# Weighted neighbour aggregation on a graph, then thirty normalized FFN steps

A Trainium2 kernel in raw Bass, and a series of changes to it. Each change is traced through the code, then its result is given.

The kernel normalizes the rows of `x`, stores them in `ln1_dram`, gathers source rows by Pool's indirect DMA, and lets the tensor engine sum them into node windows with one-hot matrices. After the self and neighbour products it runs 30 FFN steps over `NG` groups of five row tiles, as a software pipeline that `ffn_slots` unrolls into a prologue, a loop and a tail. In each step a group passes through `tanh_rows`, `sum_u`, `silu_rows`, `high_part`, `low_part`, `transposes`, `evict`, `products` and `next_rows`, spread over the scalar, vector, Pool and tensor engines. Within these steps all order between engines comes from hand-written semaphores whose awaited values are computed from the running group number k = `it * NG + g`. `NG` is 5: the assert on `RING * C` keeps `NT` at or below 28, and the five-banks-back wait in `products` agrees with `z_bank` from one step to the next only when `NG * NP` is a multiple of `ZB`.

## The inputs

The reference program's inputs, by name, type and shape:

~~~text
x: float32 [3125, 256]
src: int32 [50000]
dst: int32 [50000]
edge_weight: float32 [50000]
L0_gnn_W_self: float32 [256, 256]
L0_gnn_W_neigh: float32 [256, 256]
L0_gnn_bias: float32 [256]
L0_ffn_ln_w: float32 [256]
L0_ffn_ln_b: float32 [256]
L0_ffn_W: float32 [256, 256]
L0_ffn_b: float32 [256]
~~~

## The kernel

This version passes the check below.

~~~python
from contextlib import ExitStack
import concourse.bass as bass
from concourse import mybir
F32 = mybir.dt.float32
F16 = mybir.dt.float16
I32 = mybir.dt.int32
ALU = mybir.AluOpType
ACT = mybir.ActivationFunctionType
AX_X = mybir.AxisListType.X
def gnn_ffn_kernel(nc, x, src, dst, edge_weight, w_self, w_neigh, gnn_bias, ln_w, ln_b, w_ffn, b_ffn, out):
    N, C = x.shape
    E = src.shape[0]
    STEPS = 30
    LN_EPS = 1e-5
    EPS_WSUM = 1e-8
    EPS_NORM = 1e-12
    Y_SCALE = 100.0
    P = 125
    NT = N // P
    PT = 128
    KC = C // 128
    GT = 5
    NG = NT // GT
    W = 64
    W_SHIFT = 6
    EG = 256
    RQ = 98
    GROUPS = 2 * RQ
    LAST = E - (GROUPS - 1) * EG
    SPAN = N + W
    RING = 28
    RG = RING // 2
    SEG = 4
    SEGS = RING // SEG
    BODIES = GROUPS // RG
    assert N == NT * P and NT == NG * GT and C == 256 and 0 < LAST <= EG and E >= EG
    assert NT * KC * P <= RING * C and GROUPS % RG == 0 and RING % SEG == 0 and 1 << W_SHIFT == W
    ln1_dram = nc.dram_tensor("ln1_scratch", [N, C], F32, kind="Internal").ap()
    with ExitStack() as ctx:
        def sb(name, shape, dt=F32):
            return ctx.enter_context(nc.sbuf_tensor(name, shape, dt))
        def sem(name):
            return ctx.enter_context(nc.semaphore(name))
        x_sb = sb("x_sb", [P, NT, C])
        y_sb = sb("y_sb", [P, NT, C])
        work = sb("work", [P, NT, C])
        gath = sb("gath", [128, RING, C])
        hT = gath[:, :, :].rearrange("p r c -> p (r c)").bitcast(F16)[:, 0:NT * KC * 2 * PT].rearrange(
            "p (t k s n) -> p t k s n", t=NT, k=KC, s=2)[:, :, :, :, 0:P]
        lnT = sb("lnT", [128, 2, KC, P])
        numT = sb("numT", [128, KC + 1, SPAN])
        h16 = numT[0:P, :, :].rearrange("p a c -> p (a c)").bitcast(F16)[:, 0:NT * 2 * C].rearrange(
            "p (s t c) -> p s t c", t=NT, s=2)
        iota_f = sb("iota_f", [128, SPAN])
        small_i = sb("small_i", [128, 2, EG], I32)
        rows_w = sb("rows_w", [128, 2, EG])
        rows_d = sb("rows_d", [128, 2, EG])
        rows_s = sb("rows_s", [128, 2, EG])
        src_i = sb("src_i", [128, 2, EG], I32)
        tab_cols = sb("tab_cols", [128, 4])
        tab_max = sb("tab_max", [128, 2])
        tab_int = sb("tab_int", [128, 2], I32)
        tab = sb("tab", [1, GROUPS, 2], I32)
        dstT = sb("dstT", [128, GROUPS + 1, 2])
        wT = sb("wT", [128, GROUPS + 1, 2])
        srcT = sb("srcT", [128, GROUPS * 2 + RING], I32)
        idx = sb("idx", [128, RING], I32)
        onehot = sb("onehot", [128, 2, 2, W])
        ident = sb("ident", [128, 128])
        ident16 = sb("ident16", [128, 128], F16)
        ones = sb("ones", [128, 128])
        w_raw = sb("w_raw", [128, 3, KC, C])
        w_fold = sb("w_fold", [128, KC, C])
        wT_all = sb("wT_all", [128, 4, KC, C])
        w16 = sb("w16", [128, 2, KC, C], F16)
        rowmean = sb("rowmean", [128, KC])
        lnw_bc = sb("lnw_bc", [128, C])
        bias_bc = sb("bias_bc", [P, C])
        bff_bc = sb("bff_bc", [P, C])
        lnb_col = sb("lnb_col", [128, KC])
        lnb_mat = sb("lnb_mat", [128, KC, P])
        st = sb("st", [P, NT, 6])
        mv = sb("mv", [P, NT, 2])
        rstd = sb("rstd", [P, NT])
        ssq = sb("ssq", [P, NT])
        sd = sb("sd", [P, NT])
        mhalf = sb("mhalf", [P, GT])
        var_step = sb("var_step", [P, NG, 4, GT])
        ZB = 5
        psA = ctx.enter_context(nc.psum_tensor("psA", [128, 3, 512], F32))
        psB = ctx.enter_context(nc.psum_tensor("psB", [128, ZB, 512], F32))
        s_dst = sem("dst_loaded")
        s_src = sem("src_loaded")
        s_wts = sem("edge_weights_loaded")
        s_x = [sem(f"x_loaded_{g}") for g in range(NG)]
        s_par = sem("parameters_loaded")
        s_ident = sem("ident_made")
        s_cst = sem("constants_made")
        s_dve = sem("vector_chain")
        s_act = sem("scalar_chain")
        s_tabT = sem("table_transposed")
        s_tabE = sem("table_evicted")
        s_stat0 = sem("x_stats_ready")
        s_ln1 = sem("ln1_made")
        s_ln1w = sem("ln1_in_dram")
        s_wTt = sem("weights_transposed")
        s_wTe = sem("weights_evicted")
        s_fold = sem("weights_folded")
        s_bff = sem("ffn_bias_product")
        s_xT = sem("ln1_transposed")
        s_xTe = sem("ln1T_evicted")
        s_self = sem("self_product")
        s_selfe = sem("self_evicted")
        s_idx = sem("indices_ready")
        s_g = [sem(f"gathered_{r}") for r in range(RING)]
        s_oh = sem("onehot_ready")
        s_go = sem("gathers_go")
        s_win = sem("window_product")
        s_num = sem("window_added")
        s_pad = sem("padding_made")
        s_xoh = sem("extra_onehot_ready")
        s_xwin = sem("extra_window_product")
        s_xnum = sem("extra_window_added")
        s_neigh = sem("neigh_ready")
        s_np = sem("neigh_product")
        s_gsum = sem("gnn_row_summed")
        s_ss = sem("row_squares_summed")
        s_var = sem("x_variance_ready")
        s_sd = sem("deviation_ready")
        s_rec = sem("x_rstd_ready")
        s_y = sem("rows_ready")
        s_tanh = sem("tanh_ready")
        s_u = [sem(f"u_ready_{g}") for g in range(NG)]
        s_silu = sem("silu_ready")
        s_w16 = sem("split_weights_ready")
        s_hi = [sem(f"high_part_ready_{g}") for g in range(NG)]
        s_lo = sem("low_part_ready")
        s_bn = sem("stats_ready")
        s_rstd = sem("rstd_ready")
        s_dev = sem("variance_chain")
        s_vare = sem("variance_ready")
        s_pool = sem("pool_chain")
        s_hT = sem("h_transposed")
        s_hTe = sem("hT_evicted")
        s_z = sem("ffn_product")
        s_res = sem("result_ready")
        s_out = sem("out_written")
        block = ctx.enter_context(nc.Block())
        x_dram = x.rearrange("(t p) c -> p t c", p=P)
        ln1_out = ln1_dram.rearrange("(t p) c -> p t c", p=P)
        out_dram = out.rearrange("(t p) c -> p t c", p=P)
        psT = psA[:, :, :].rearrange("p b c -> p (b c)").bitcast(F16).rearrange("p (m n) -> p m n", n=PT)
        PAIRS = [(0, 2), (2, 4), (4, 5)]
        NP = len(PAIRS)
        HI_ON_ACT = (0, 2)
        U_ON_POOL = (1, 3)
        K_END = STEPS * NG
        LAG = 4
        def rows_of(g):
            return slice(g * GT, (g + 1) * GT)
        def z_bank(g, n):
            return (g * NP + n) % ZB
        def before(k, g, d, start, end):
            if end and g - d >= 0:
                return None
            if start and g - d < 0:
                return None
            return k - d, (g - d) % NG
        def ffn_slots(eng, slot):
            for g in range(NG):
                slot(g, g, True, False)
            with eng.Fori(1, STEPS) as it:
                for g in range(NG):
                    slot(it * NG + g, g, False, False)
            for g in range(LAG):
                slot(K_END + g, g, False, True)
        def load_edges(eng, table, tile, s):
            full = table[0:RQ * EG].rearrange("(r k) -> r k", k=EG)
            eng.dma_start(tile[0:RQ, 0, :], full).then_inc(s, 16)
            rest = table[RQ * EG:(GROUPS - 1) * EG].rearrange("(r k) -> r k", k=EG)
            eng.dma_start(tile[0:RQ - 1, 1, :], rest).then_inc(s, 16)
            tail = table[(GROUPS - 1) * EG:E].rearrange("(a k) -> a k", a=1)
            eng.dma_start(tile[RQ - 1:RQ, 1, 0:LAST], tail).then_inc(s, 16)
        def fill_edges(eng, table, tile, s):
            fill = table[E - (EG - LAST):E].rearrange("(a k) -> a k", a=1)
            eng.dma_start(tile[RQ - 1:RQ, 1, LAST:EG], fill).then_inc(s, 16)
        @block.sync
        def _(sp):
            load_edges(sp, dst, small_i, s_dst)
            fill_edges(sp, dst, small_i, s_dst)
            for g in range(NG):
                sp.dma_start(x_sb[:, g * GT:(g + 1) * GT, :], x_dram[:, g * GT:(g + 1) * GT, :]).then_inc(s_x[g], 16)
            for m, w in enumerate((w_self, w_neigh, w_ffn)):
                sp.dma_start(w_raw[:, m, :, :], w.rearrange("(k p) c -> p k c", p=128)).then_inc(s_par, 16)
            sp.dma_start(lnw_bc[:], ln_w.rearrange("(a c) -> a c", a=1).broadcast_to([128, C])).then_inc(s_par, 16)
            sp.dma_start(bias_bc[:], gnn_bias.rearrange("(a c) -> a c", a=1).broadcast_to([P, C])).then_inc(s_par, 16)
            sp.dma_start(bff_bc[:], b_ffn.rearrange("(a c) -> a c", a=1).broadcast_to([P, C])).then_inc(s_par, 16)
            sp.dma_start(lnb_col[:], ln_b.rearrange("(k p) -> p k", p=128), allow_slow_non_contiguous=True).then_inc(s_par, 16)
            for g in range(NG):
                sp.wait_ge(s_ln1, (g + 1) * GT)
                sp.dma_start(ln1_out[:, g * GT:(g + 1) * GT, :], work[:, g * GT:(g + 1) * GT, :]).then_inc(s_ln1w, 16)
            for g in range(NG):
                sp.wait_ge(s_res, g + 1)
                sp.dma_start(out_dram[:, g * GT:(g + 1) * GT, :], y_sb[:, g * GT:(g + 1) * GT, :]).then_inc(s_out, 16)
            sp.wait_ge(s_out, 16 * NG)
            sp.wait_ge(s_ln1w, 16 * NG)
        @block.gpsimd
        def _(pool):
            nc.gpsimd.memset(ident[:], 0.0).then_inc(s_pool, 1)
            pool.wait_ge(s_pool, 1)
            nc.gpsimd.affine_select(out=ident[:], in_=ident[:], compare_op=ALU.not_equal, fill=1.0, base=0,
                                    pattern=[[-1, 128]], channel_multiplier=1).then_inc(s_ident, 1)
            nc.gpsimd.memset(ones[:], 1.0).then_inc(s_cst, 1)
            nc.gpsimd.iota(iota_f[:], pattern=[[1, SPAN]], base=0, channel_multiplier=0,
                           allow_small_or_imprecise_dtypes=True).then_inc(s_cst, 1)
            nc.gpsimd.memset(mhalf[:], -0.5).then_inc(s_cst, 1)
            nc.gpsimd.memset(numT[:], 0.0).then_inc(s_num, 1)
            pool.wait_ge(s_ln1w, 16 * NG)
            with pool.Fori(0, BODIES) as i:
                for seg in range(SEGS):
                    pool.wait_ge(s_idx, i * SEGS + (seg + 1))
                    pool.sem_inc(s_go, 1)
                    for r in range(seg * SEG, (seg + 1) * SEG):
                        nc.gpsimd.indirect_dma_start(
                            out=gath[:, r, :], out_offset=None, in_=ln1_dram[:, :],
                            in_offset=bass.IndirectOffsetOnAxis(ap=idx[:, r:r + 1], axis=0)).then_inc(s_g[r], 16)
            def low_part(k, g):
                pool.wait_ge(s_hi[g], k + (NG - g))
                nc.gpsimd.tensor_tensor(h16[:, 1, rows_of(g), :], work[:, rows_of(g), :], h16[:, 0, rows_of(g), :],
                                        ALU.subtract).then_inc(s_lo, 1)
            def sum_u(k, g):
                if g in U_ON_POOL:
                    pool.wait_ge(s_tanh, k + 1)
                    nc.gpsimd.tensor_tensor(work[:, rows_of(g), :], work[:, rows_of(g), :], y_sb[:, rows_of(g), :],
                                            ALU.add).then_inc(s_u[g], NG)
            def rstd_of(k, g):
                pool.wait_ge(s_vare, k + 1)
                nc.gpsimd.tensor_tensor(rstd[:, rows_of(g)], var_step[:, g, 3, :], mhalf[:, :], ALU.pow).then_inc(s_rstd, 1)
            def slot(k, g, start, end):
                if not end:
                    sum_u(k, g)
                if b := before(k, g, 1, start, end):
                    low_part(*b)
                if b := before(k, g, 2, start, end):
                    rstd_of(*b)
            pool.wait_ge(s_cst, 3)
            pool.wait_ge(s_y, NG * NP)
            ffn_slots(pool, slot)
        @block.scalar
        def _(act):
            load_edges(act, src, src_i, s_src)
            fill_edges(act, src, src_i, s_src)
            act.wait_ge(s_dve, 1)
            load_edges(act, edge_weight, rows_w, s_wts)
            for g in range(NG):
                act.wait_ge(s_var, g + 1)
                nc.scalar.activation(sd[:, g * GT:(g + 1) * GT], rstd[:, g * GT:(g + 1) * GT], ACT.Sqrt).then_inc(s_sd, 1)
            for m in range(4):
                act.wait_ge(s_wTt, m + 1)
                nc.scalar.copy(wT_all[:, m, :, :], psB[:, m % 2, 0:KC * C].rearrange("p (k c) -> p k c", k=KC)).then_inc(s_wTe, 1)
            for t in range(NT):
                act.wait_ge(s_xT, t + 1)
                if t >= 2:
                    act.wait_ge(s_self, t - 1)
                nc.scalar.copy(lnT[:, t % 2, :, :], psA[:, t % 2, 0:KC * P].rearrange("p (k n) -> p k n", k=KC)).then_inc(s_xTe, 1)
            for t in range(NT):
                act.wait_ge(s_gsum, t + 1)
                nc.scalar.activation(work[:, t, :], y_sb[:, t, :], ACT.Square, accum_out=ssq[:, t:t + 1]).then_inc(s_ss, 1)
            act.wait_ge(s_ss, NT)
            nc.scalar.activation(sd[:, :], ssq[:, :], ACT.Sqrt).then_inc(s_sd, 1)
            act.wait_ge(s_dve, 4)
            nc.scalar.activation(sd[:, :], rstd[:, :], ACT.Sqrt).then_inc(s_sd, 1)
            def evict(k, g):
                act.wait_ge(s_hT, k + 1)
                nc.scalar.copy(hT[:, rows_of(g), :, :, :].rearrange("p j k s n -> p (j k s) n"),
                               psT[:, 0:GT * KC * 2, 0:P]).then_inc(s_hTe, 1)
            def tanh_rows(k, g):
                act.wait_ge(s_y, k * NP + NP)
                nc.scalar.activation(work[:, rows_of(g), :], y_sb[:, rows_of(g), :], ACT.Tanh, scale=1.0 / Y_SCALE).then_inc(s_tanh, 1)
            def silu_rows(k, g):
                act.wait_ge(s_u[g], k + (NG - g))
                nc.scalar.activation(work[:, rows_of(g), :], work[:, rows_of(g), :], ACT.Silu, scale=1.0 / Y_SCALE).then_inc(s_silu, 1)
            def high_part(k, g):
                if g in HI_ON_ACT:
                    act.wait_ge(s_silu, k + 1)
                    nc.scalar.copy(h16[:, 0, rows_of(g), :], work[:, rows_of(g), :]).then_inc(s_hi[g], NG)
            def slot(k, g, start, end):
                if not end:
                    tanh_rows(k, g)
                if b := before(k, g, 1, start, end):
                    silu_rows(*b)
                if b := before(k, g, 3, start, end):
                    evict(*b)
                if b := before(k, g, 1, start, end):
                    high_part(*b)
            act.wait_ge(s_sd, NG + 2)
            ffn_slots(act, slot)
        @block.vector
        def _(dve):
            nc.vector.memset(rows_w[:], 0.0).then_inc(s_dve, 1)
            nc.vector.memset(srcT[:], 0).then_inc(s_tabE, 1)
            nc.vector.memset(dstT[:, GROUPS, :], 0.0).then_inc(s_pad, 1)
            nc.vector.memset(wT[:, GROUPS, :], 0.0).then_inc(s_pad, 1)
            nc.vector.memset(tab_max[:], 0.0).then_inc(s_xnum, 1)
            dve.wait_ge(s_dst, 64)
            nc.vector.tensor_copy(rows_d[0:RQ, :, :], small_i[0:RQ, :, :]).then_inc(s_tabE, 1)
            dve.wait_ge(s_tabE, 2)
            nc.vector.tensor_reduce(tab_cols[0:RQ, 0:2], rows_d[0:RQ, :, :], AX_X, ALU.min).then_inc(s_tabE, 1)
            nc.vector.tensor_reduce(tab_max[0:RQ, :], rows_d[0:RQ, :, :], AX_X, ALU.max).then_inc(s_tabE, 1)
            dve.wait_ge(s_tabE, 4)
            nc.vector.tensor_tensor(tab_int[0:RQ, :], tab_max[0:RQ, :], tab_cols[0:RQ, 0:2], ALU.subtract).then_inc(s_tabE, 1)
            for q in range(2):
                nc.vector.tensor_scalar(rows_d[0:RQ, q, :], rows_d[0:RQ, q, :], tab_cols[0:RQ, q:q + 1], None,
                                        ALU.subtract).then_inc(s_tabE, 1)
            dve.wait_ge(s_tabE, 7)
            nc.vector.tensor_scalar(small_i[0:RQ, 0, 0:2], tab_int[0:RQ, :], W_SHIFT, None,
                                    ALU.arith_shift_right).then_inc(s_tabE, 1)
            dve.wait_ge(s_tabE, 8)
            nc.vector.tensor_scalar(tab_cols[0:RQ, 2:4], small_i[0:RQ, 0, 0:2], 1.0, None, ALU.add).then_inc(s_tabE, 1)
            dve.wait_ge(s_src, 64)
            nc.vector.tensor_copy(rows_s[0:RQ, :, :], src_i[0:RQ, :, :]).then_inc(s_tabE, 1)
            def x_stats(g):
                tiles = range(g * GT, (g + 1) * GT)
                dve.wait_ge(s_x[g], 16)
                for t in tiles:
                    nc.vector.bn_stats(st[:, t, :], x_sb[:, t, :]).then_inc(s_stat0, 1)
                dve.wait_ge(s_stat0, g * 2 * GT + GT)
                for t in tiles:
                    nc.vector.bn_aggr(mv[:, t, :], st[:, t, :]).then_inc(s_stat0, 1)
                dve.wait_ge(s_stat0, (g + 1) * 2 * GT)
                nc.vector.tensor_scalar(rstd[:, g * GT:(g + 1) * GT], mv[:, g * GT:(g + 1) * GT, 1], LN_EPS, None,
                                        ALU.add).then_inc(s_var, 1)
            def x_scale(g):
                dve.wait_ge(s_sd, g + 1)
                nc.vector.reciprocal(ssq[:, g * GT:(g + 1) * GT], sd[:, g * GT:(g + 1) * GT]).then_inc(s_rec, 1)
                dve.wait_ge(s_rec, g + 1)
                for t in range(g * GT, (g + 1) * GT):
                    nc.vector.tensor_scalar(work[:, t, :], x_sb[:, t, :], mv[:, t, 0:1], ssq[:, t:t + 1],
                                            ALU.subtract, ALU.mult).then_inc(s_ln1, 1)
            x_stats(0)
            per = GROUPS * 2
            dve.wait_ge(s_tabT, 1)
            nc.vector.tensor_copy(srcT[:, 0:per].rearrange("p (g h) -> p h g", h=2),
                                  psA[:, 0, 0:per].rearrange("p (h g) -> p h g", h=2)).then_inc(s_tabE, 1)
            dve.wait_ge(s_tabT, 2)
            nc.vector.tensor_copy(dstT[:, 0:GROUPS, :].rearrange("p g h -> p h g"),
                                  psA[:, 1, 0:per].rearrange("p (h g) -> p h g", h=2)).then_inc(s_tabE, 1)
            dve.wait_ge(s_tabT, 3)
            nc.vector.tensor_copy(tab[:, :, :].rearrange("p g a -> p a g"), psB[0:1, 0, 0:2 * GROUPS].rearrange("p (a g) -> p a g", a=2)).then_inc(s_tabE, 1)
            dve.wait_ge(s_tabT, 4)
            nc.vector.tensor_copy(wT[:, 0:GROUPS, :].rearrange("p g h -> p h g"),
                                  psB[:, 1, 0:per].rearrange("p (h g) -> p h g", h=2)).then_inc(s_tabE, 1)
            dve.wait_ge(s_tabE, 14)
            for seg in range(SEGS):
                a = seg * SEG
                nc.vector.tensor_copy(idx[:, a:a + SEG], srcT[:, a:a + SEG]).then_inc(s_idx, 1)
            for g in range(NG):
                if g + 1 < NG:
                    x_stats(g + 1)
                x_scale(g)
            dve.wait_ge(s_par, 7 * 16)
            for k in range(KC):
                nc.vector.tensor_tensor(w_fold[:, k, :], w_raw[:, 2, k, :], lnw_bc[:, :], ALU.mult).then_inc(s_fold, 1)
            dve.wait_ge(s_fold, KC)
            nc.vector.tensor_reduce(rowmean[:, :], w_fold[:, :, :], AX_X, ALU.add).then_inc(s_fold, 1)
            dve.wait_ge(s_fold, KC + 1)
            nc.vector.tensor_scalar(tab_max[:, :], rowmean[:, :], 1.0 / C, None, ALU.mult).then_inc(s_fold, 1)
            dve.wait_ge(s_fold, KC + 2)
            for k in range(KC):
                nc.vector.tensor_scalar(w_fold[:, k, :], w_fold[:, k, :], tab_max[:, k:k + 1], Y_SCALE * float(C) ** 0.5,
                                        ALU.subtract, ALU.mult).then_inc(s_fold, 1)
            for k in range(KC):
                nc.vector.tensor_copy(lnb_mat[:, k, :], lnb_col[:, k:k + 1].broadcast_to([128, P])).then_inc(s_fold, 1)
            dve.wait_ge(s_wTe, 4)
            nc.vector.tensor_copy(w16[:, 0, :, :], wT_all[:, 3, :, :]).then_inc(s_w16, 1)
            dve.wait_ge(s_w16, 1)
            nc.vector.tensor_tensor(w16[:, 1, :, :], wT_all[:, 3, :, :], w16[:, 0, :, :], ALU.subtract).then_inc(s_w16, 1)
            nc.vector.tensor_copy(ident16[:, :], ident[:, :]).then_inc(s_w16, 1)
            dve.wait_ge(s_bff, 1)
            nc.vector.tensor_tensor(bff_bc[:, :], bff_bc[:, :], psB[0:P, 0, 0:C], ALU.add).then_inc(s_fold, 1)
            dve.wait_ge(s_fold, KC + 2 + 2 * KC + 1)
            nc.vector.tensor_scalar(bff_bc[:, :], bff_bc[:, :], Y_SCALE, None, ALU.mult).then_inc(s_fold, 1)
            for t in range(NT):
                dve.wait_ge(s_self, t + 1)
                nc.vector.tensor_tensor(y_sb[:, t, :], psB[0:P, (t + 1) % 2, 0:C], bias_bc[:, :], ALU.add).then_inc(s_selfe, 1)
            extra = dve.alloc_register("vector_extra_windows")
            column = dve.alloc_register("window_column")
            entry = [dve.alloc_register(f"vector_entry_{n}") for n in range(2 * RG)]
            dve.reg_mov(extra, 0)
            def make_onehot(o, g, k, s):
                for h in range(2):
                    nc.vector.tensor_scalar(o[:, h, :], iota_f[:, 0:W] if k is None else iota_f[:, bass.ds(k * W, W)],
                                            dstT[:, bass.ds(g, 1), h], wT[:, bass.ds(g, 1), h],
                                            ALU.is_equal, ALU.mult).then_inc(s, 1)
            def add_window(at, slot, s):
                cols = numT[:, :, bass.ds(at, W)]
                nc.vector.tensor_tensor(cols, cols, psB[:, slot, 0:(KC + 1) * W].rearrange("p (c w) -> p c w", w=W),
                                        ALU.add).then_inc(s, 1)
            dve.wait_ge(s_pad, 2)
            dve.wait_ge(s_cst, 3)
            make_onehot(onehot[:, 0, :, :], 0, None, s_oh)
            with dve.Fori(0, BODIES) as i:
                dve.load(entry, tab[0:1, bass.ds(i * RG, RG), :].rearrange("a g b -> a (g b)"))
                for j in range(RG):
                    g = i * RG + j
                    make_onehot(onehot[:, (j + 1) % 2, :, :], g + 1, None, s_oh)
                    dve.wait_ge(s_win, g + 1)
                    dve.wait_ge(s_num, g + 1)
                    dve.wait_ge(s_xnum, dve.snap(extra, min_val=0, max_val=GROUPS * SPAN // W) + 1)
                    add_window(dve.snap(entry[2 * j], min_val=0, max_val=N - 1), j % 2, s_num)
                    count = dve.snap(entry[2 * j + 1], min_val=1, max_val=SPAN // W)
                    with dve.If(count > 1):
                        dve.reg_add(column, entry[2 * j], W)
                        with dve.Fori(1, count) as k:
                            done = dve.snap(extra, min_val=0, max_val=GROUPS * SPAN // W)
                            make_onehot(onehot[:, j % 2, :, :], g, k, s_xoh)
                            dve.wait_ge(s_num, g + 2)
                            dve.wait_ge(s_xnum, done + 1)
                            dve.wait_ge(s_xwin, done + 1)
                            add_window(dve.snap(column, min_val=0, max_val=N - 1), j % 2, s_xnum)
                            dve.reg_add(column, column, W)
                            dve.reg_add(extra, extra, 1)
                    if j % 2:
                        a = (j // 2) * SEG
                        nc.vector.tensor_copy(idx[:, a:a + SEG],
                                              srcT[:, bass.ds((i + 1) * RING + a, SEG)]).then_inc(s_idx, 1)
            dve.wait_ge(s_idx, SEGS * (BODIES + 1))
            nc.vector.tensor_scalar(numT[:, KC, 0:N], numT[:, KC, 0:N], EPS_WSUM, None, ALU.max).then_inc(s_neigh, 1)
            dve.wait_ge(s_neigh, 1)
            nc.vector.reciprocal(numT[:, KC, 0:N], numT[:, KC, 0:N]).then_inc(s_neigh, 1)
            dve.wait_ge(s_neigh, 2)
            for k in range(KC):
                nc.vector.tensor_tensor(numT[:, k, 0:N], numT[:, k, 0:N], numT[:, KC, 0:N], ALU.mult).then_inc(s_neigh, 1)
            for t in range(NT):
                dve.wait_ge(s_np, t + 1)
                nc.vector.tensor_tensor(y_sb[:, t, :], psB[0:P, t % 2, 0:C], y_sb[:, t, :], ALU.add).then_inc(s_gsum, 1)
            dve.wait_ge(s_sd, NG + 1)
            nc.vector.tensor_scalar(rstd[:, :], sd[:, :], EPS_NORM, None, ALU.max).then_inc(s_dve, 1)
            dve.wait_ge(s_dve, 2)
            nc.vector.reciprocal(ssq[:, :], rstd[:, :]).then_inc(s_dve, 1)
            dve.wait_ge(s_dve, 3)
            for t in range(NT):
                nc.vector.scalar_tensor_tensor(out=x_sb[:, t, :], in0=y_sb[:, t, :], scalar=ssq[:, t:t + 1],
                                               in1=x_sb[:, t, :], op0=ALU.mult, op1=ALU.add).then_inc(s_neigh, 1)
            for t in range(NT):
                dve.wait_ge(s_neigh, 2 + KC + t + 1)
                nc.vector.bn_stats(st[:, t, :], x_sb[:, t, :]).then_inc(s_neigh, 1)
            dve.wait_ge(s_neigh, 2 + KC + 2 * NT)
            for t in range(NT):
                nc.vector.bn_aggr(mv[:, t, :], st[:, t, :]).then_inc(s_neigh, 1)
            dve.wait_ge(s_neigh, 2 + KC + 3 * NT)
            nc.vector.tensor_scalar(rstd[:, :], mv[:, :, 1], LN_EPS, None, ALU.add).then_inc(s_dve, 1)
            dve.wait_ge(s_sd, NG + 2)
            nc.vector.reciprocal(ssq[:, :], sd[:, :]).then_inc(s_dve, 1)
            dve.wait_ge(s_dve, 5)
            nc.vector.tensor_scalar(ssq[:, :], ssq[:, :], Y_SCALE, None, ALU.mult).then_inc(s_dve, 1)
            dve.wait_ge(s_dve, 6)
            for t in range(NT):
                ins = nc.vector.tensor_scalar(y_sb[:, t, :], x_sb[:, t, :], mv[:, t, 0:1], ssq[:, t:t + 1],
                                              ALU.subtract, ALU.mult)
                if t % GT + 1 in [b for _, b in PAIRS]:
                    ins.then_inc(s_y, 1)
            def sum_u(k, g):
                if g not in U_ON_POOL:
                    dve.wait_ge(s_tanh, k + 1)
                    nc.vector.tensor_tensor(work[:, rows_of(g), :], work[:, rows_of(g), :], y_sb[:, rows_of(g), :],
                                            ALU.add).then_inc(s_u[g], NG)
            def high_part(k, g):
                if g in HI_ON_ACT:
                    return
                dve.wait_ge(s_silu, k + 1)
                nc.vector.tensor_copy(h16[:, 0, rows_of(g), :], work[:, rows_of(g), :]).then_inc(s_hi[g], NG)
            def stats(k, g):
                dve.wait_ge(s_silu, k + 1)
                for t in range(g * GT, (g + 1) * GT):
                    nc.vector.bn_stats(st[:, t, :], work[:, t, :]).then_inc(s_bn, 1)
            def differences(k, g):
                sg = st[:, rows_of(g), :]
                dve.wait_ge(s_bn, k * GT + GT)
                nc.vector.tensor_tensor(var_step[:, g, 0, :], sg[:, :, 1], sg[:, :, 4], ALU.subtract).then_inc(s_dev, 1)
                nc.vector.scalar_tensor_tensor(out=var_step[:, g, 1, :], in0=sg[:, :, 2], scalar=C * LN_EPS, in1=sg[:, :, 5],
                                               op0=ALU.add, op1=ALU.add).then_inc(s_dev, 1)
            def square(k, g):
                dve.wait_ge(s_dev, k * 3 + 1)
                nc.vector.scalar_tensor_tensor(out=var_step[:, g, 2, :], in0=var_step[:, g, 0, :], scalar=C / 4.0, in1=var_step[:, g, 0, :],
                                               op0=ALU.mult, op1=ALU.mult).then_inc(s_dev, 1)
            def variance(k, g):
                dve.wait_ge(s_dev, k * 3 + 3)
                nc.vector.tensor_tensor(var_step[:, g, 3, :], var_step[:, g, 2, :], var_step[:, g, 1, :], ALU.add).then_inc(s_vare, 1)
            def next_rows(k, g, n):
                a, b = PAIRS[n]
                dve.wait_ge(s_z, k * NP + (n + 1))
                for j in range(a, b):
                    ins = nc.vector.scalar_tensor_tensor(
                        out=y_sb[:, g * GT + j, :], in0=psB[0:P, z_bank(g, n), (j - a) * C:(j - a + 1) * C],
                        scalar=rstd[:, g * GT + j:g * GT + j + 1], in1=bff_bc[:, :], op0=ALU.mult, op1=ALU.add)
                ins.then_inc(s_y, 1)
            def slot(k, g, start, end):
                b2, b3 = before(k, g, 2, start, end), before(k, g, LAG, start, end)
                if b2:
                    differences(*b2)
                if b3:
                    dve.wait_ge(s_rstd, b3[0] + 1)
                    next_rows(*b3, 0)
                if b2:
                    square(*b2)
                if b3:
                    next_rows(*b3, 1)
                if b2:
                    variance(*b2)
                if b3:
                    next_rows(*b3, 2)
                if not end:
                    sum_u(k, g)
                if b := before(k, g, 1, start, end):
                    high_part(*b)
                if b := before(k, g, 1, start, end):
                    stats(*b)
            ffn_slots(dve, slot)
            for g in range(NG):
                dve.wait_ge(s_y, (K_END + g + 1) * NP)
                nc.vector.scalar_tensor_tensor(out=y_sb[:, rows_of(g), :], in0=y_sb[:, rows_of(g), :], scalar=1.0 / Y_SCALE,
                                               in1=x_sb[:, rows_of(g), :], op0=ALU.mult, op1=ALU.add).then_inc(s_res, 1)
        @block.tensor
        def _(pe):
            def transpose(o, i, n):
                return nc.tensor.transpose(o, i, ident[0:n, 0:n])
            pe.wait_ge(s_ident, 1)
            pe.wait_ge(s_tabE, 10)
            for table, o, s in ((rows_s, psA[:, 0, :], None), (rows_d, psA[:, 1, :], None)):
                for h in range(2):
                    for q in range(2):
                        at = h * GROUPS + q * RQ
                        mm = transpose(o[:, at:at + RQ], table[0:RQ, q, h * 128:(h + 1) * 128], RQ)
                mm.then_inc(s_tabT, 1)
            for c in range(4):
                mm = transpose(psB[0:1, 0, c * RQ:(c + 1) * RQ], tab_cols[0:RQ, c:c + 1], RQ)
            mm.then_inc(s_tabT, 1)
            pe.wait_ge(s_wts, 48)
            for h in range(2):
                for q in range(2):
                    at = h * GROUPS + q * RQ
                    mm = transpose(psB[:, 1, at:at + RQ], rows_w[0:RQ, q, h * 128:(h + 1) * 128], RQ)
            mm.then_inc(s_tabT, 1)
            pe.wait_ge(s_par, 7 * 16)
            pe.wait_ge(s_tabE, 14)
            for m in range(4):
                if m >= 2:
                    pe.wait_ge(s_wTe, m - 1)
                if m == 3:
                    pe.wait_ge(s_fold, KC + 2 + 2 * KC)
                for ki in range(KC):
                    for ko in range(KC):
                        w = w_raw[:, m, ko, ki * 128:(ki + 1) * 128] if m < 3 else w_fold[:, ko, ki * 128:(ki + 1) * 128]
                        mm = transpose(psB[:, m % 2, ki * C + ko * 128:ki * C + (ko + 1) * 128], w, 128)
                mm.then_inc(s_wTt, 1)
            pe.wait_ge(s_wTe, 4)
            for k in range(KC):
                mm = nc.tensor.matmul(psB[0:P, 0, 0:C], lnb_mat[:, k, :], wT_all[:, 2, k, :], start=(k == 0), stop=(k == KC - 1))
            mm.then_inc(s_bff, 1)
            pe.wait_ge(s_ln1, NT)
            for t in range(NT + 1):
                if t < NT:
                    if t >= 2:
                        pe.wait_ge(s_xTe, t - 1)
                    for k in range(KC):
                        mm = transpose(psA[:, t % 2, k * P:(k + 1) * P], work[:, t, k * 128:(k + 1) * 128], P)
                    mm.then_inc(s_xT, 1)
                if t >= 1:
                    n = t - 1
                    pe.wait_ge(s_xTe, n + 1)
                    if n == 1:
                        pe.wait_ge(s_fold, KC + 2 + 2 * KC + 1)
                    if n >= 2:
                        pe.wait_ge(s_selfe, n - 1)
                    for k in range(KC):
                        mm = nc.tensor.matmul(psB[0:P, (n + 1) % 2, 0:C], lnT[:, n % 2, k, :], wT_all[:, 0, k, :],
                                              start=(k == 0), stop=(k == KC - 1))
                    mm.then_inc(s_self, 1)
            pe.wait_ge(s_selfe, NT)
            pe.wait_ge(s_cst, 3)
            extra = pe.alloc_register("tensor_extra_windows")
            entry = [pe.alloc_register(f"tensor_entry_{n}") for n in range(2 * RG)]
            pe.reg_mov(extra, 0)
            def window(j, s):
                for c in range(KC + 1):
                    for h in range(2):
                        rows = gath[:, 2 * j + h, c * 128:(c + 1) * 128] if c < KC else ones[:, :]
                        mm = nc.tensor.matmul(psB[:, j % 2, c * W:(c + 1) * W], rows, onehot[:, j % 2, h, :],
                                              start=(h == 0), stop=(h == 1))
                mm.then_inc(s, 1)
            pe.wait_ge(s_num, 1)
            with pe.Fori(0, BODIES) as i:
                pe.load(entry, tab[0:1, bass.ds(i * RG, RG), :].rearrange("a g b -> a (g b)"))
                for j in range(RG):
                    g = i * RG + j
                    for h in range(2):
                        pe.wait_ge(s_g[2 * j + h], i * 16 + 16)
                    pe.wait_ge(s_oh, g * 2 + 2)
                    window(j, s_win)
                    count = pe.snap(entry[2 * j + 1], min_val=1, max_val=SPAN // W)
                    with pe.If(count > 1):
                        with pe.Fori(1, count) as k:
                            pe.wait_ge(s_xoh, pe.snap(extra, min_val=0, max_val=GROUPS * SPAN // W) * 2 + 2)
                            window(j, s_xwin)
                            pe.reg_add(extra, extra, 1)
            pe.wait_ge(s_neigh, 2 + KC)
            for t in range(NT):
                if t >= 2:
                    pe.wait_ge(s_gsum, t - 1)
                for k in range(KC):
                    mm = nc.tensor.matmul(psB[0:P, t % 2, 0:C], numT[:, k, t * P:(t + 1) * P], wT_all[:, 1, k, :],
                                          start=(k == 0), stop=(k == KC - 1))
                mm.then_inc(s_np, 1)
            pe.wait_ge(s_gsum, NT)
            def transposes(k, g):
                pe.wait_ge(s_lo, k + 1)
                for j in range(GT):
                    for c in range(KC):
                        for part in range(2):
                            mm = nc.tensor.transpose(psT[:, (j * KC + c) * 2 + part, 0:P],
                                                     h16[:, part, g * GT + j, c * 128:(c + 1) * 128],
                                                     ident16[0:P, 0:P])
                mm.then_inc(s_hT, 1)
            def products(k, g):
                pe.wait_ge(s_hTe, k + 1)
                for n, (a, b) in enumerate(PAIRS):
                    pe.wait_ge(s_y, k * NP + (n + 1 + NG * NP - ZB))
                    for j in range(a, b):
                        terms = [(c, hp, wp) for c in range(KC) for hp, wp in ((0, 0), (0, 1), (1, 0))]
                        for c, hp, wp in terms:
                            mm = nc.tensor.matmul(psB[0:P, z_bank(g, n), (j - a) * C:(j - a + 1) * C],
                                                  hT[:, g * GT + j, c, hp, :], w16[:, wp, c, :],
                                                  start=((c, hp, wp) == terms[0]), stop=((c, hp, wp) == terms[-1]))
                    mm.then_inc(s_z, 1)
            def slot(k, g, start, end):
                if b := before(k, g, 2, start, end):
                    if c := before(k, g, 3, start, end):
                        pe.wait_ge(s_hTe, c[0] + 1)
                    transposes(*b)
                if b := before(k, g, 3, start, end):
                    products(*b)
            pe.wait_ge(s_w16, 3)
            ffn_slots(pe, slot)
_INS = ['x', 'src', 'dst', 'edge_weight', 'L0_gnn_W_self', 'L0_gnn_W_neigh', 'L0_gnn_bias', 'L0_ffn_ln_w',
        'L0_ffn_ln_b', 'L0_ffn_W', 'L0_ffn_b']
def kernel(**inputs):
    import numpy as _np
    import concourse.bacc as _bacc
    from concourse import mybir as _mybir
    from concourse.bass_utils import run_bass_kernel_spmd as _run
    nc = _bacc.Bacc("TRN2", target_bir_lowering=False, num_devices=1)
    arrays, args = {}, []
    for name in _INS:
        a = _np.ascontiguousarray(inputs[name])
        arrays[f"in_{name}_dram"] = a
        args.append(nc.dram_tensor(f"in_{name}_dram", a.shape, _mybir.dt.from_np(a.dtype), kind="ExternalInput").ap())
    out = nc.dram_tensor("out_0_dram", inputs['x'].shape, _mybir.dt.float32, kind="ExternalOutput").ap()
    gnn_ffn_kernel(nc, *args, out)
    r = _run(nc, [arrays], core_ids=[0])
    return r.results[0]["out_0_dram"]
~~~

## The check

Each version is built for the chip and then run in the instruction-level simulator with its race detector on. The run must end, and the outputs must be finite and agree with the reference within bounds. A version can fail by a data race (a PSUM bank conflict among them), a semaphore race, a deadlock, NaN or inf, wrong values, a read of memory that it has not written, or a refusal by the build. The simulator fills memory that was never written with NaN and refuses most reads of bytes that still belong to an earlier tile.

## Change 1, to the kernel above

~~~diff
--- before.py
+++ after.py
@@ -130,10 +130,10 @@
         s_rec = sem("x_rstd_ready")
         s_y = sem("rows_ready")
         s_tanh = sem("tanh_ready")
-        s_u = [sem(f"u_ready_{g}") for g in range(NG)]
+        s_u = sem("u_ready")
         s_silu = sem("silu_ready")
         s_w16 = sem("split_weights_ready")
-        s_hi = [sem(f"high_part_ready_{g}") for g in range(NG)]
+        s_hi = sem("high_part_ready")
         s_lo = sem("low_part_ready")
         s_bn = sem("stats_ready")
         s_rstd = sem("rstd_ready")
@@ -152,8 +152,8 @@
         psT = psA[:, :, :].rearrange("p b c -> p (b c)").bitcast(F16).rearrange("p (m n) -> p m n", n=PT)
         PAIRS = [(0, 2), (2, 4), (4, 5)]
         NP = len(PAIRS)
-        HI_ON_ACT = (0, 2)
-        U_ON_POOL = (1, 3)
+        HI_ON_ACT = ()
+        U_ON_POOL = ()
         K_END = STEPS * NG
         LAG = 4
         def rows_of(g):
@@ -225,14 +225,14 @@
                             out=gath[:, r, :], out_offset=None, in_=ln1_dram[:, :],
                             in_offset=bass.IndirectOffsetOnAxis(ap=idx[:, r:r + 1], axis=0)).then_inc(s_g[r], 16)
             def low_part(k, g):
-                pool.wait_ge(s_hi[g], k + (NG - g))
+                pool.wait_ge(s_hi, k + 1)
                 nc.gpsimd.tensor_tensor(h16[:, 1, rows_of(g), :], work[:, rows_of(g), :], h16[:, 0, rows_of(g), :],
                                         ALU.subtract).then_inc(s_lo, 1)
             def sum_u(k, g):
                 if g in U_ON_POOL:
                     pool.wait_ge(s_tanh, k + 1)
                     nc.gpsimd.tensor_tensor(work[:, rows_of(g), :], work[:, rows_of(g), :], y_sb[:, rows_of(g), :],
-                                            ALU.add).then_inc(s_u[g], NG)
+                                            ALU.add).then_inc(s_u, 1)
             def rstd_of(k, g):
                 pool.wait_ge(s_vare, k + 1)
                 nc.gpsimd.tensor_tensor(rstd[:, rows_of(g)], var_step[:, g, 3, :], mhalf[:, :], ALU.pow).then_inc(s_rstd, 1)
@@ -278,12 +278,12 @@
                 act.wait_ge(s_y, k * NP + NP)
                 nc.scalar.activation(work[:, rows_of(g), :], y_sb[:, rows_of(g), :], ACT.Tanh, scale=1.0 / Y_SCALE).then_inc(s_tanh, 1)
             def silu_rows(k, g):
-                act.wait_ge(s_u[g], k + (NG - g))
+                act.wait_ge(s_u, k + 1)
                 nc.scalar.activation(work[:, rows_of(g), :], work[:, rows_of(g), :], ACT.Silu, scale=1.0 / Y_SCALE).then_inc(s_silu, 1)
             def high_part(k, g):
                 if g in HI_ON_ACT:
                     act.wait_ge(s_silu, k + 1)
-                    nc.scalar.copy(h16[:, 0, rows_of(g), :], work[:, rows_of(g), :]).then_inc(s_hi[g], NG)
+                    nc.scalar.copy(h16[:, 0, rows_of(g), :], work[:, rows_of(g), :]).then_inc(s_hi, 1)
             def slot(k, g, start, end):
                 if not end:
                     tanh_rows(k, g)
@@ -464,12 +464,12 @@
                 if g not in U_ON_POOL:
                     dve.wait_ge(s_tanh, k + 1)
                     nc.vector.tensor_tensor(work[:, rows_of(g), :], work[:, rows_of(g), :], y_sb[:, rows_of(g), :],
-                                            ALU.add).then_inc(s_u[g], NG)
+                                            ALU.add).then_inc(s_u, 1)
             def high_part(k, g):
                 if g in HI_ON_ACT:
                     return
                 dve.wait_ge(s_silu, k + 1)
-                nc.vector.tensor_copy(h16[:, 0, rows_of(g), :], work[:, rows_of(g), :]).then_inc(s_hi[g], NG)
+                nc.vector.tensor_copy(h16[:, 0, rows_of(g), :], work[:, rows_of(g), :]).then_inc(s_hi, 1)
             def stats(k, g):
                 dve.wait_ge(s_silu, k + 1)
                 for t in range(g * GT, (g + 1) * GT):
~~~

This change replaces the per-group semaphores `s_u[g]` and `s_hi[g]` with one `s_u` and one `s_hi` that count groups, and gives every `sum_u` and `high_part` to the vector engine. Two things are to be checked: whether `s_u` at `k + 1` implies that group `k` of `work` is summed, and whether `s_hi` at `k + 1` implies that its `h16` high part is written.

With `U_ON_POOL = ()` the test `if g not in U_ON_POOL` holds in every vector slot, and Pool's `if g in U_ON_POOL` holds in none. Every increment of `s_u` comes from the vector queue, one per k, in the order k = 0, 1, 2 and on. The Trainium skill's PSUM page calls that queue strict FIFO, and it feeds one eight-stage pipe, so the sums complete in that order. `s_u` stands at k until `sum_u(k)` completes. The wait `act.wait_ge(s_u, k + 1)` in `silu_rows` therefore passes on summed rows.

With `HI_ON_ACT = ()` the scalar `high_part` does nothing. The vector one runs `NG` - 1 times in the prologue, 29 * `NG` times in the loop and once in the tail, which makes 30 * `NG`, one for each k in order. Each copy first waits for `s_silu` at k + 1, which only the scalar engine raises, and then adds 1 to `s_hi`. Only the copy of group k lifts `s_hi` from k to k + 1, so `pool.wait_ge(s_hi, k + 1)` in `low_part` finds that part of `h16` written.

Verdict: it passes the check.

Result: the version passed the check.

## Change 2, on top of change 1

~~~diff
--- before.py
+++ after.py
@@ -153,7 +153,7 @@
         PAIRS = [(0, 2), (2, 4), (4, 5)]
         NP = len(PAIRS)
         HI_ON_ACT = ()
-        U_ON_POOL = ()
+        U_ON_POOL = (1, 3)
         K_END = STEPS * NG
         LAG = 4
         def rows_of(g):
~~~

This change moves `sum_u` for groups 1 and 3 to the Pool engine, while groups 0, 2 and 4 stay on the vector engine and all five count on the one `s_u`. Two things are to be checked: whether `s_u` at `k + 1` implies that `sum_u` of group `k` has finished, and whether Pool's order of `sum_u`, `low_part` and `rstd_of` can always progress.

`s_u` starts at 0, and `silu_rows(0)` waits for it at 1. Group 0 is summed by the vector engine after `s_tanh` reaches 1. Group 1 is summed by Pool, as the first FFN instruction in its queue, after `s_tanh` reaches 2. `tanh_rows(1)` raises that 2, and it stands before `silu_rows(0)` in the scalar queue, so Pool does not need silu to have run. No wait links Pool's `sum_u(1)` to the vector engine's `sum_u(0)`.

Either sum can therefore bring `s_u` to 1. If Pool's finishes first, `silu_rows(0)` passes while group 0 of `work` still holds only the tanh, or is being rewritten by the vector engine. The value k + 1 does not imply that group k is summed.

Pool slot k holds `sum_u(k)`, `low_part(k-1)` and `rstd_of(k-2)`. They wait for `tanh_rows(k)`, `high_part(k-1)` and `variance(k-2)`, all of slot k. In these slots the vector engine waits on Pool directly only for `rstd_of(k-4)`, of Pool slot k-2, and through `silu_rows(k-1)` for `sum_u(k-1)`, of Pool slot k-1, so this order closes no circle. The fault is the race at silu's wait.

Verdict: it fails with a semaphore race.

Result: the version failed with a semaphore race.

~~~text
SemaphoreRace: Activation (I-453) waits for semaphore $172 u_ready >= 1, which can be met by DVE (I-2084) (incremented it to 1) and also by Pool (I-226) (incremented it to 2): on hardware the wait may pass after either.
~~~

## Change 3, on top of change 1

~~~diff
--- before.py
+++ after.py
@@ -155,7 +155,7 @@
         HI_ON_ACT = ()
         U_ON_POOL = ()
         K_END = STEPS * NG
-        LAG = 4
+        LAG = 3
         def rows_of(g):
             return slice(g * GT, (g + 1) * GT)
         def z_bank(g, n):
@@ -239,10 +239,10 @@
             def slot(k, g, start, end):
                 if not end:
                     sum_u(k, g)
-                if b := before(k, g, 1, start, end):
-                    low_part(*b)
                 if b := before(k, g, 2, start, end):
                     rstd_of(*b)
+                if not end:
+                    low_part(k, g)
             pool.wait_ge(s_cst, 3)
             pool.wait_ge(s_y, NG * NP)
             ffn_slots(pool, slot)
@@ -287,12 +287,12 @@
             def slot(k, g, start, end):
                 if not end:
                     tanh_rows(k, g)
-                if b := before(k, g, 1, start, end):
-                    silu_rows(*b)
-                if b := before(k, g, 3, start, end):
+                if b := before(k, g, 2, start, end):
                     evict(*b)
-                if b := before(k, g, 1, start, end):
-                    high_part(*b)
+                if not end:
+                    silu_rows(k, g)
+                if not end:
+                    high_part(k, g)
             act.wait_ge(s_sd, NG + 2)
             ffn_slots(act, slot)
         @block.vector
@@ -499,6 +499,8 @@
                 b2, b3 = before(k, g, 2, start, end), before(k, g, LAG, start, end)
                 if b2:
                     differences(*b2)
+                if not end:
+                    sum_u(k, g)
                 if b3:
                     dve.wait_ge(s_rstd, b3[0] + 1)
                     next_rows(*b3, 0)
@@ -511,11 +513,9 @@
                 if b3:
                     next_rows(*b3, 2)
                 if not end:
-                    sum_u(k, g)
-                if b := before(k, g, 1, start, end):
-                    high_part(*b)
-                if b := before(k, g, 1, start, end):
-                    stats(*b)
+                    stats(k, g)
+                if not end:
+                    high_part(k, g)
             ffn_slots(dve, slot)
             for g in range(NG):
                 dve.wait_ge(s_y, (K_END + g + 1) * NP)
@@ -634,11 +634,11 @@
                                                   start=((c, hp, wp) == terms[0]), stop=((c, hp, wp) == terms[-1]))
                     mm.then_inc(s_z, 1)
             def slot(k, g, start, end):
-                if b := before(k, g, 2, start, end):
-                    if c := before(k, g, 3, start, end):
+                if b := before(k, g, 1, start, end):
+                    if c := before(k, g, 2, start, end):
                         pe.wait_ge(s_hTe, c[0] + 1)
                     transposes(*b)
-                if b := before(k, g, 3, start, end):
+                if b := before(k, g, 2, start, end):
                     products(*b)
             pe.wait_ge(s_w16, 3)
             ffn_slots(pe, slot)
~~~

This change shortens `LAG` to 3, runs several stages one slot earlier and reorders the scalar, vector and Pool slots. Two things are to be checked: whether the reordered waits on `s_u`, `s_silu`, `s_hi` and `s_rstd` form no cycle, and whether `products` writes a `psB` bank only after `next_rows` has read its previous contents, including where `z_bank` wraps from group 3 to group 0.

Slot k now holds, on scalar, `tanh_rows(k)`, `evict(k-2)`, `silu_rows(k)`; on vector, `sum_u(k)`, `next_rows(k-3)`, `variance(k-2)`, `high_part(k)`; on Pool, `rstd_of(k-2)`, `low_part(k)`; on tensor, `transposes(k-1)`, `products(k-2)`. Inside the slot one chain runs from `tanh_rows(k)` through `sum_u(k)`, `silu_rows(k)` and `high_part(k)` to `low_part(k)`. `evict(k-2)` needs `transposes(k-2)` of tensor slot k-1. `next_rows(k-3)` needs `rstd_of(k-3)` and `products(k-3)`, both of slot k-1. Pool looks at vector slot k, but the vector engine looks at no Pool slot after k-1. The waits form no cycle.

Number the products q = 3k + n. With `NG` at 5, `NG * NP` is 15, so `z_bank` equals q % 5 and a bank's previous user is q - 5. `s_y` enters at 15, and `next_rows` for q raises it to 16 + q. `products` waits for 3k + n + 1 + 15 - 5 = q + 11, which is the read of q - 5. Bank 0 passes from group 3, q = 10, to group 0 of the next step, q = 15, which waits for 26: exactly that read.

Verdict: it passes the check.

Result: the version passed the check.

## Change 4, on top of change 1

~~~diff
--- before.py
+++ after.py
@@ -152,8 +152,8 @@
         psT = psA[:, :, :].rearrange("p b c -> p (b c)").bitcast(F16).rearrange("p (m n) -> p m n", n=PT)
         PAIRS = [(0, 2), (2, 4), (4, 5)]
         NP = len(PAIRS)
-        HI_ON_ACT = ()
-        U_ON_POOL = ()
+        HI_ON_ACT = (0, 2)
+        U_ON_POOL = (1, 3)
         K_END = STEPS * NG
         LAG = 4
         def rows_of(g):
~~~

This change gives `high_part` of groups 0 and 2 to the scalar engine and `sum_u` of groups 1 and 3 to Pool, with the single `s_hi` and `s_u` kept. Two things are to be checked: whether `s_u` at `k + 1` implies that group `k` of `work` is summed, and whether `s_hi` at `k + 1` implies that group `k` of `h16` is written.

`silu_rows(0)` waits for `s_u` at 1. `sum_u(0)` is on the vector engine behind `s_tanh` at 1, and `sum_u(1)` is on Pool behind `s_tanh` at 2. The scalar queue issues `tanh_rows(1)` before `silu_rows(0)`, so Pool's condition can be met before silu runs. Neither sum waits for the other, so the first increment may be Pool's. `silu_rows(0)` then reads group 0 of `work` before the vector engine has added `y_sb`. `s_u` at k + 1 does not imply that group k is summed.

`s_hi` is also raised by two engines. Group 0's scalar copy stands before `silu_rows(1)`, on which the vector copy of group 1 waits, so that pair is ordered. The scalar copy of group 2 follows `silu_rows(2)`, which needs `sum_u(2)`; in vector slot 2 that sum stands before `high_part(1)`. Copies 1 and 2 are unordered, and `low_part(1)` can pass at 2 on the wrong one.

Every `high_part` waits for `s_silu`, which `silu_rows(0)` raises first, so the race on `s_u` is met before the one on `s_hi`.

Verdict: it fails with a semaphore race.

Result: the version failed with a semaphore race.

~~~text
SemaphoreRace: Activation (I-453) waits for semaphore $172 u_ready >= 1, which can be met by DVE (I-2092) (incremented it to 1) and also by Pool (I-226) (incremented it to 2): on hardware the wait may pass after either.
~~~
